# A change to a kernel

A Trainium2 kernel in raw Bass. Each change is traced through the code before it is run; then its result is given, and at the end why.

## The inputs

From the reference program:

~~~python
kernel_name = 'mk_decoder_postln_d1_seqx_r4_7f59ad'
~~~

The reference program's inputs, by name, type and shape:

~~~text
x: float32 [1, 2048, 256]
ctx_1024: float32 [1, 1601, 256]
itok_BxS_8_8191: int32 [1, 2048]
itok_BxS2_1_8191: int32 [1, 1601]
mask_BxSxS2_if1: int32 [1, 2048, 1601]
L0_attn_W_in: float32 [1024, 256]
L0_attn_conv_w: float32 [512, 4]
L0_attn_conv_b: float32 [512]
L0_attn_W_x: float32 [48, 512]
L0_attn_W_dt: float32 [512, 16]
L0_attn_dt_bias: float32 [512]
L0_attn_A_log: float32 [512, 16]
L0_attn_D_skip: float32 [512]
L0_attn_W_out: float32 [256, 512]
L0_xattn_W_q: float32 [256, 256]
L0_xattn_W_k: float32 [256, 256]
L0_xattn_W_v: float32 [256, 256]
L0_xattn_W_o: float32 [256, 256]
L0_ffn_wf: float32 [256, 256]
L0_ffn_uf: float32 [256, 256]
L0_ffn_bf: float32 [256]
L0_ffn_wi: float32 [256, 256]
L0_ffn_ui: float32 [256, 256]
L0_ffn_bi: float32 [256]
L0_ffn_wc: float32 [256, 256]
L0_ffn_uc: float32 [256, 256]
L0_ffn_bc: float32 [256]
L0_ffn_wo: float32 [256, 256]
L0_ffn_uo: float32 [256, 256]
L0_ffn_bo: float32 [256]
L0_ffn_in_c: float32 [256]
~~~

## The kernel

This version passes the check below. Parts that the changes do not touch are left out, as marked.

~~~python
import concourse.bass as bass
from concourse import mybir
from contextlib import ExitStack
F32 = mybir.dt.float32
BF16 = mybir.dt.bfloat16
I32 = mybir.dt.int32
ALU = mybir.AluOpType
ACT = mybir.ActivationFunctionType
AX = mybir.AxisListType
P = 128
L = 2048
D = 256
# ... lines 13 to 15 left out
TAPS = 4
S2 = 1601
H = 16
HD = D // H
CH = 512
NC = L // CH
LT = CH // P
DB = DI // P
DK = D // P
KT = (S2 + P - 1) // P
KLAST = S2 - (KT - 1) * P
HG = 4
G = H // HG
# ... lines 29 to 38 left out
def wait_alone(eng, sem, value, passed):
    eng.wait_ge(sem, value)
    eng.sem_inc(passed, 1)
def keys_values(nc, io, keep, scratch):
    with ExitStack() as ctx:
# ... lines 44 to 65 left out
        with nc.Block() as block:
            @block.sync
            def _(sp):
# ... lines 69 to 83 left out
            def _(pool):
# ... lines 85 to 88 left out
            def _(pe):
# ... lines 90 to 96 left out
                for t in range(KT):
                    rows = P if t < KT - 1 else KLAST
# ... lines 99 to 106 left out
            def second(act, u):
# ... lines 108 to 110 left out
                act.copy(kpart[:, m, 1, lo:lo + w], krest[:, m, lo:lo + w]).then_inc(k2_done, 1)
            @block.scalar
            def _(act):
                for u, (m, n) in enumerate(units):
                    lo, w = cuts[n]
                    act.wait_ge(k_done, u + 1)
                    act.copy(kpart[:, m, 0, lo:lo + w], ps[u][:, 0:w]).then_inc(k1_done, 1)
# ... lines 118 to 120 left out
                for t in range(KT):
                    rows = P if t < KT - 1 else KLAST
                    act.wait_ge(v_done, t + 1)
                    act.copy(V1[0:rows, t, :, 0:HD],
                             ps[t % 8][0:rows, 0:D].rearrange("p (h e) -> p h e", h=H)).then_inc(v_out, 1)
            @block.vector
            def _(dve):
# ... lines 128 to 140 left out
                dve.tensor_reduce(pmax[:], posf[:], AX.X, ALU.max).then_inc(bias_step, 1)
# ... lines 142 to 151 left out
def ssm_inputs(nc, io, keep, ssm, scratch):
    with ExitStack() as ctx:
# ... lines 154 to 184 left out
        with nc.Block() as block:
            @block.sync
            def _(sp):
# ... lines 188 to 197 left out
                with nc.allow_non_contiguous_dma(reason="512 values once"):
# ... lines 199 to 212 left out
            def _(pe):
# ... lines 214 to 265 left out
            def _(act):
# ... lines 267 to 272 left out
                def proj_out(c):
                    for m in range(DB):
# ... lines 275 to 279 left out
                        act.copy(proj[:, c % 2, m, HALO:], ps[j % 4][:]).then_inc(s["inproj_out"], 1)
# ... lines 281 to 287 left out
                def duT_out(c):
                    for t in range(LT):
                        b = bank()
                        act.copy(duT[:, LT * c + t, :], b[:]).then_inc(s["ring_out"], 1)
# ... lines 292 to 295 left out
                for c in range(NC):
# ... lines 297 to 311 left out
                    act.copy(xdbc[:], ps[4][0:R + 2 * NS, :]).then_inc(s["xdbc_out"], 1)
# ... lines 313 to 325 left out
            def _(pool):
# ... lines 327 to 334 left out
            def _(dve):
# ... lines 336 to 338 left out
                for c in range(NC):
# ... lines 340 to 342 left out
                    for k in reversed(range(TAPS)):
                        for m in range(DB):
                            step = TAPS * DB * c + DB * (TAPS - 1 - k) + m
# ... lines 346 to 350 left out
                            else:
                                dve.wait_ge(s["conv_step"], step - DB + 1)
# ... lines 353 to 374 left out
def ssm_scan(nc, io, keep, ssm, scratch):
    with ExitStack() as ctx:
# ... lines 377 to 399 left out
        with nc.Block() as block:
# ... lines 401 to 404 left out
            def _(sp):
# ... lines 406 to 415 left out
            def _(pool):
# ... lines 417 to 427 left out
            def _(act):
                def body(n):
                    for c in range(NC):
                        for t in range(LT):
# ... lines 432 to 434 left out
                            act.mul(bT[:, c % 2, t, :], duT[:, LT * c + t, :],
                                    bc[:, LT * c + t, bass.ds(n + BN, 1)]).then_inc(bT_set, 1)
                        for d in range(DB):
                            act.activation(dA[:, c % 2, d, :], delta[:, d, c * CH:(c + 1) * CH], ACT.Exp,
                                           scale=A[:, d, bass.ds(n, 1)]).then_inc(dA_set, 1)
                looped(act, body)
            @block.tensor
            def _(pe):
# ... lines 443 to 462 left out
                def body(n):
                    for c in range(NC):
# ... lines 465 to 467 left out
                        elif not (isinstance(n, int) and n == 0):
# ... lines 469 to 472 left out
            def _(dve):
                dve.memset(y[:], 0.0).then_inc(y_zero, 1)
                dve.wait_ge(y_zero, 1)
                def add_up(n, c, t):
                    dve.wait_ge(h_in, after(n, c, t + 1))
                    dve.scalar_tensor_tensor(y[:, LT * c + t, :], hps[t][:], bc[:, LT * c + t, bass.ds(n + CN, 1)],
# ... lines 479 to 508 left out
                dve.tensor_reduce(keep["zeros"][:], macc[:], AX.X, ALU.add).then_inc(m_cnt, 1)
class Norm:
    def __init__(self, nc, ctx, name):
# ... lines 512 to 515 left out
        self.step = ctx.enter_context(nc.semaphore(name + "_step"))
        self.root = ctx.enter_context(nc.semaphore(name + "_root"))
        self.steps = 2 * LT + 2
    def vector(self, dve, c, r, out, ready, inc):
        base = self.steps * c
        dve.wait_ge(*ready)
        for t in range(LT):
            dve.bn_stats(self.stats[:, t, :], r(t)).then_inc(self.step, 1)
        for t in range(LT):
            dve.wait_ge(self.step, base + t + 1)
            dve.bn_aggr(self.mv[:, t, :], self.stats[:, t, :]).then_inc(self.step, 1)
        dve.wait_ge(self.step, base + 2 * LT)
        dve.tensor_scalar(self.std[:], self.mv[:, :, 1], EPS, None, ALU.add).then_inc(self.step, 1)
        dve.wait_ge(self.root, c + 1)
        dve.reciprocal(self.std[:], self.std[:]).then_inc(self.step, 1)
        dve.wait_ge(self.step, base + 2 * LT + 2)
# ... lines 532 to 534 left out
    def scalar(self, act, c):
        act.wait_ge(self.step, self.steps * c + 2 * LT + 1)
        act.activation(self.std[:], self.std[:], ACT.Sqrt).then_inc(self.root, 1)
def ssm_output(nc, io, keep, scratch):
    with ExitStack() as ctx:
# ... lines 540 to 564 left out
        with nc.Block() as block:
            @block.sync
            def _(sp):
# ... lines 568 to 576 left out
                with nc.allow_non_contiguous_dma(reason="512 values once"):
# ... lines 578 to 595 left out
            def _(pe):
# ... lines 597 to 637 left out
            def _(act):
                for c in range(NC):
                    norm.scalar(act, c)
                    for k in range(DK):
# ... lines 642 to 644 left out
                        act.copy(x1T[:, k, :], ps[6 + k][:]).then_inc(s["x1T_done"], 1)
                    for m in range(DK):
# ... lines 647 to 653 left out
                        act.copy(qpart[:, c % 2, m, 0, :], qs[:, m, :]).then_inc(s["q1_done"], 1)
                    for m in range(DK):
                        act.wait_ge(s["qrest_done"], DK * c + m + 1)
                        act.copy(qpart[:, c % 2, m, 1, :], qrest[:, m, :]).then_inc(s["q2_done"], 1)
            @block.vector
            def _(dve):
# ... lines 660 to 699 left out
def attention(nc, io, keep, scratch, X):
    with ExitStack() as ctx:
# ... lines 702 to 705 left out
        pX = ctx.enter_context(nc.psum_tensor("pv_ps", [P, CH], F32))
        Kg = [sb(f"Kg{g}", [ROWS_B, HG, S2], BF16) for g in range(G)]
        Qg = [sb(f"Qg{g}", [ROWS_B, HG, CH], BF16) for g in range(G)]
        PB = 4
        PT = sb("PT", [P, PB, HG, CH])
        NM = HG * LT
# ... lines 712 to 719 left out
        k_ld = [sem(f"K{g}_loaded") for g in range(G)]
        q_ld = [sem(f"Q{g}_loaded") for g in range(G)]
        m_ld = [sem(f"M{g}_loaded") for g in range(G)]
        names = ("mask_loaded", "rows_set", "a_done", "a_max", "half_step", "mT_done", "mT_read",
                 "m_step", "b_done", "exp_done", "pv_done", "x_out", "neg_loaded",
                 "x_started", "loads_started")
        s = {n: sem(n) for n in names}
        UA = 2 * NM
        UB = KT * HG
        NB = 3
        TB, TP, TX = 3, PB, 1
        def krows(t):
            return P if t < KT - 1 else KLAST
        with nc.Block() as block:
            def item(qc, g, per):
                return qc * (G * per) + g * per
            @block.sync
            def _(sp):
                def load_k(g):
                    for j, part in enumerate(KPART):
                        src = scratch["kd"][part, g * HG * HD:(g + 1) * HG * HD, :]
                        sp.dma_start(Kg[g][j * HD:(j + 1) * HD], src.rearrange("(h e) n -> e h n", h=HG)).then_inc(
                            k_ld[g], 16)
                    sp.dma_start(Kg[g][ONES0:ONES0 + 3], scratch["kbd"][:, g * HG:(g + 1) * HG, :]).then_inc(
                        k_ld[g], 16)
                def load_q(qc, g):
                    for j, part in enumerate(QPART):
                        src = scratch["qd"][part, g * HG * HD:(g + 1) * HG * HD, bass.ds(qc * CH, CH)]
                        sp.dma_start(Qg[g][j * HD:(j + 1) * HD], src.rearrange("(h e) n -> e h n", h=HG)).then_inc(
                            q_ld[g], 16)
                def load_mask(qc, at):
                    src = scratch["md"][bass.ds(qc * CH, CH), :].rearrange("(t p) n -> p t n", p=P)
                    sp.dma_start(MB[:, bass.ds(at, LT), :], src).then_inc(s["mask_loaded"], 16)
                def load_m(qc, g):
                    wait_alone(sp, s["m_step"], item(qc, g, 3) + 3, s["loads_started"])
# ... lines 755 to 757 left out
                sp.wait_ge(s["rows_set"], 2 * G)
# ... lines 759 to 764 left out
                for g in (2, 3):
                    load_q(0, g)
                    load_k(g)
                def chunk(qc, last):
                    if not last:
                        at = sp.snap((qc + 1) % 2 * LT)
                        wait_alone(sp, s["mask_loaded"], 16 * (qc + 1), s["loads_started"])
                    for g in range(G):
                        if not last and g == 0:
                            sp.wait_ge(s["b_done"], item(qc, g, UB) + 1)
                        if not (last and g == G - 1):
                            load_m(qc + (g + 1) // G, (g + 1) % G)
                        if not last:
                            if g == 0:
                                load_mask(qc + 1, at)
                            wait_alone(sp, s["b_done"], item(qc, g, UB) + UB, s["loads_started"])
                            load_q(qc + 1, g)
                with sp.Fori(0, NC - 1) as qc:
                    chunk(qc, False)
                chunk(NC - 1, True)
            @block.gpsimd
            def _(pool):
                for g in range(G):
                    pool.memset(Kg[g][ONES0:], 1.0).then_inc(s["rows_set"], 1)
                    pool.memset(Qg[g][ONES0:], 1.0).then_inc(s["rows_set"], 1)
            @block.tensor
            def _(pe):
                def max_unit(qc, g, a, masked):
                    hh, t, hf = a // (2 * LT), a // 2 % LT, a % 2
                    if a == 0:
                        pe.wait_ge(q_ld[g], qc * (16 * NPAIR) + 16 * NPAIR)
                        pe.wait_ge(k_ld[g], 16 * (NPAIR + 1))
                        if masked:
                            pe.wait_ge(s["mask_loaded"], qc * 16 + 16)
                    if not (isinstance(qc, int) and qc == 0 and g == 0 and a < 2):
                        pe.wait_ge(s["a_max"], item(qc, g, UA) + a - 1)
                    for j in range(2):
                        lo = MSTEP * (2 * hf + j)
                        out = pA[a % 2][:, j, 0:MW]
                        mm = pe.matmul(out, Qg[g][0:ROWS_A, hh, t * P:(t + 1) * P], Kg[g][0:ROWS_A, hh, lo:lo + MW],
                                       start=True, stop=not masked)
                        if masked:
                            mm = pe.matmul(out, negI[:], MB[:, bass.ds((qc % 2) * LT + t, 1), lo:lo + MW],
                                           start=False, stop=True)
                    mm.then_inc(s["a_done"], 1)
                def max_rows(qc, g):
                    pe.wait_ge(s["half_step"], item(qc, g, 3) + 3)
                    pe.transpose(pA[0][0:NM, 0, 0:P], nmax[:, g % 2, :], keep["ident"][:]).then_inc(s["mT_done"], 1)
                def exp_unit(qc, g, t, hh, masked):
                    b = t * HG + hh
                    if b == 0:
                        pe.wait_ge(m_ld[g], qc * 48 + 48)
                    back = NB if b >= NB else {0: 1, 1: 3, 2: 2}[b]
                    pe.wait_ge(s["exp_done"], item(qc, g, UB) + (b - back + 1 if b >= NB else 1 - back) + TB)
                    out = pB[b % NB][0:krows(t)]
                    mm = pe.matmul(out, Kg[g][:, hh, t * P:t * P + krows(t)], Qg[g][:, hh, :],
                                   start=True, stop=not masked)
                    if masked:
                        for qt in range(LT):
                            mm = pe.matmul(out[:, qt * P:(qt + 1) * P],
                                           MB[:, bass.ds((qc % 2) * LT + qt, 1), t * P:t * P + krows(t)], negI[:],
                                           start=False, stop=(qt == LT - 1))
                    mm.then_inc(s["b_done"], 1)
                def values(qc, g, t):
                    pe.wait_ge(s["exp_done"], item(qc, g, UB) + HG * (t + 1) + TB)
                    if t == 0:
                        pe.wait_ge(s["x_out"], item(qc, g, 1) + TX)
                    for hh in range(HG):
                        mm = pe.matmul(pX[2 * HD * hh:2 * HD * (hh + 1), :],
                                       V1[0:krows(t), t, g * HG + hh, :],
                                       PT[0:krows(t), (KT * g + t) % PB, hh, :],
                                       start=(t == 0), stop=(t == KT - 1), skip_group_check=True)
                    mm.then_inc(s["pv_done"], 1)
                def chunk(qc, last, masked):
                    nc.disable_value_cache = masked
                    for g in range(G):
                        run(qc, g, last, masked)
                    nc.disable_value_cache = False
                def run(qc, g, last, masked):
                    qa, ga = qc + (g + 2) // G, (g + 2) % G
# ... lines 845 to 870 stand in the diff
                    max_rows(0, 0)
                    pe.wait_ge(s["mT_read"], 1)
                    for a in range(UA):
                        max_unit(0, 1, a, masked)
                pe.wait_ge(s["neg_loaded"], 16)
                zeros = pe.value_load(keep["flag"][0:1, 0:1], min_val=0, max_val=1)
                with pe.If(zeros > 0):
                    start(True)
                with pe.Else():
                    start(False)
                with pe.Fori(0, NC - 1) as qc:
                    with pe.If(zeros > 0):
                        chunk(qc, False, True)
                    with pe.Else():
                        chunk(qc, False, False)
                with pe.If(zeros > 0):
                    chunk(NC - 1, True, True)
                with pe.Else():
                    chunk(NC - 1, True, False)
# ... lines 890 to 895 stand in the diff
                            b = t * HG + hh
                            act.wait_ge(s["b_done"], item(qc, g, UB) + b + 1)
                            if hh == 0:
# ... lines 899 to 906 stand in the diff
            @block.vector
            def _(dve):
                dve.sem_inc(s["x_out"], TX)
                dve.sem_inc(s["pv_done"], TP)
                def maxima(qc, g, lo, hi):
                    for a in range(lo, hi):
                        dve.wait_ge(s["a_done"], item(qc, g, UA) + a + 1)
                        if a == 0 and not (isinstance(qc, int) and qc == 0 and g < 2):
                            dve.wait_ge(s["half_step"], item(qc, g, 3) - 3)
                        dve.tensor_reduce(half[:, g % 2, a // 2, a % 2:a % 2 + 1], pA[a % 2][:, :, 0:MW], AX.XY,
                                          ALU.max, negate=True).then_inc(s["a_max"], 1)
                def both(qc, g):
                    dve.wait_ge(s["a_max"], item(qc, g, UA) + UA)
                    if not (isinstance(qc, int) and qc == 0 and g < 2):
                        dve.wait_ge(s["mT_done"], item(qc, g, 1) - 1)
                    dve.tensor_reduce(nmax[:, g % 2, :], half[:, g % 2], AX.X, ALU.min).then_inc(s["half_step"], 1)
                    dve.wait_ge(s["half_step"], item(qc, g, 3) + 1)
                    dve.tensor_scalar(allm[:, g % 2, :], nmax[:, g % 2, :], MASKED / 2, 3e38, ALU.is_gt,
                                      ALU.mult).then_inc(s["half_step"], 1)
                    dve.wait_ge(s["half_step"], item(qc, g, 3) + 2)
                    dve.scalar_tensor_tensor(nmax[:, g % 2, :], allm[:, g % 2, :], 3e38, nmax[:, g % 2, :],
                                             ALU.mult, ALU.add).then_inc(s["half_step"], 1)
                def split(qc, g):
                    pm = pA[0][0:NM, 0, 0:P]
                    part = mpart[:, g % 2]
                    rest = mrest[:, g % 2, :]
                    at = item(qc, g, 3)
                    dve.wait_ge(s["mT_done"], item(qc, g, 1) + 1)
                    if isinstance(qc, int) and qc == 0 and g < 2:
                        pass
                    elif g >= 2:
                        dve.wait_ge(m_ld[g - 2], qc * 48 + 48)
                    else:
                        dve.wait_ge(m_ld[g + 2], qc * 48)
                    dve.tensor_copy(part[:, 0, :], pm).then_inc(s["m_step"], 1)
                    dve.wait_ge(s["m_step"], at + 1)
                    dve.tensor_tensor(rest, pm, part[:, 0, :], ALU.subtract).then_inc(s["mT_read"], 1)
                    dve.wait_ge(s["mT_read"], item(qc, g, 1) + 1)
                    dve.tensor_copy(part[:, 1, :], rest).then_inc(s["m_step"], 1)
                    dve.wait_ge(s["m_step"], at + 2)
                    dve.tensor_tensor(part[:, 2, :], rest, part[:, 1, :], ALU.subtract).then_inc(s["m_step"], 1)
                def run(qc, g, last):
                    qa, ga = qc + (g + 2) // G, (g + 2) % G
                    ahead = not (last and g >= G - 2)
                    if ahead:
                        maxima(qa, ga, 0, 4)
                    if not (last and g == G - 1):
                        split(qc + (g + 1) // G, (g + 1) % G)
                    if ahead:
                        maxima(qa, ga, 4, UA)
                        both(qa, ga)
                maxima(0, 0, 0, UA)
                both(0, 0)
                split(0, 0)
                maxima(0, 1, 0, UA)
                both(0, 1)
                with dve.Fori(0, NC - 1) as qc:
                    for g in range(G):
                        run(qc, g, False)
                for g in range(G):
                    run(NC - 1, g, True)
def tail(nc, io, keep, scratch, X, out):
    with ExitStack() as ctx:
        sb = lambda n, s, t=F32: ctx.enter_context(nc.sbuf_tensor(n, s, t))
        sem = lambda n: ctx.enter_context(nc.semaphore(n))
        ps = [ctx.enter_context(nc.psum_tensor(f"t_ps{i}", [P, 512], F32)) for i in range(8)]
        sel = sb("sel", [P, P])
        wo = sb("wo", [P, G, D])
        gates = ("f", "i", "c")
        w = {g: sb(f"ffn_w{g}", [P, DK, D]) for g in (*gates, "o")}
        uw = {g: sb(f"ffn_u{g}", [P, DK, D]) for g in (*gates, "o")}
        gb = sb("gb", [P, 3, DK])
        bo = sb("bo", [1, D])
        onerow = sb("onerow", [1, P])
        c0 = sb("c0", [P, DK])
        x1 = sb("x1r", [P, 2, LT, D])
        rec = sb("rec", [P, 2, CH])
        on = sb("on", [P, G, CH])
        r2 = sb("r2", [P, LT, D])
        x2 = sb("x2", [P, 2, LT, D])
# ... lines 987 to 990 left out
        hh = sb("hh", [P, LT, D])
# ... lines 992 to 1002 left out
        with nc.Block() as block:
            @block.sync
            def _(sp):
# ... lines 1006 to 1011 left out
                with nc.allow_non_contiguous_dma(reason="256 values once"):
# ... lines 1013 to 1031 left out
            def _(pool):
                pool.memset(onerow[:], 1.0).then_inc(s["row_set"], 1)
            @block.tensor
            def _(pe):
# ... lines 1036 to 1043 left out
                def sums(c):
                    for g in range(G):
                        j = G * c + g
                        if j >= 2:
                            pe.wait_ge(s["den_done"], j - 1)
                        pe.matmul(ps[j % 2][:], sel[:], X[:, g, c * CH:(c + 1) * CH], start=True,
                                  stop=True).then_inc(s["sum_done"], 1)
                sums(0)
                for c in range(NC):
                    pe.wait_ge(s["on_done"], G * (c + 1))
                    for t in range(LT):
                        if c and t % 2 == 0:
                            pe.wait_ge(s["r_done"], 2 * (c - 1) + t // 2 + 1)
                        for g in range(G):
                            mm = pe.matmul(ps[2 + t // 2][:, (t % 2) * D:(t % 2 + 1) * D],
                                           on[:, g, t * P:(t + 1) * P], wo[:, g, :], start=(g == 0),
                                           stop=(g == G - 1))
# ... lines 1061 to 1072 left out
                    for j, g in enumerate(gates):
                        for m in range(DK):
# ... lines 1075 to 1077 left out
                            elif r == 0:
# ... lines 1079 to 1092 left out
            def _(act):
                act.wait_ge(s["gb_set"], 1)
                for c in range(NC):
                    norm2.scalar(act, c)
                    for k in range(DK):
# ... lines 1098 to 1100 left out
                        act.copy(x2T[:, k, :], ps[4 + k][:]).then_inc(s["x2T_done"], 1)
# ... lines 1102 to 1109 left out
                    for i in range(2):
# ... lines 1111 to 1113 left out
                        act.activation(hh[:, 2 * i:2 * i + 2, :], ps[4 + i][:].rearrange("p (t n) -> p t n", t=2),
# ... lines 1115 to 1117 left out
            def _(dve):
# ... lines 1119 to 1122 left out
                def divide(c):
                    for g in range(G):
                        j = G * c + g
# ... lines 1126 to 1135 left out
                        dve.tensor_tensor(on[:, g, :], X[:, g, c * CH:(c + 1) * CH], rec[:, j % 2, :],
                                          ALU.mult).then_inc(s["on_done"], 1)
                divide(0)
                for c in range(NC):
# ... lines 1140 to 1158 left out
                    for m in range(DK):
                        last = dve.scalar_tensor_tensor(cs[:, m, :], act_g["f"][:, m, :], c0[:, m:m + 1], ig[:, m, :],
# ... lines 1161 to 1163 left out
                    dve.tensor_tensor(hh[:], hh[:], x2[:, c % 2], ALU.add).then_inc(s["r3_done"], 1)
                    if c >= 2:
                        dve.wait_ge(st[c % 2], 16 * (c // 2))
                    norm3.vector(dve, c, lambda t: hh[:, t, :], lambda t: res[:, c % 2, t, :],
                                 (s["r3_done"], c + 1), s["res_done"])
def program(nc, io, out):
# ... lines 1170 to 1174 left out
    with ExitStack() as ctx:
        keep = {
            "ident": ctx.enter_context(nc.sbuf_tensor("ident", [P, P], F32)),
            "V1": ctx.enter_context(nc.sbuf_tensor("V1", [P, KT, H, 2 * HD], F32)),
            "zeros": ctx.enter_context(nc.sbuf_tensor("zeros", [P, 1], F32)),
            "flag": ctx.enter_context(nc.sbuf_tensor("flag", [1, 1], I32)),
        }
        keys_values(nc, io, keep, scratch)
        with nc.sbuf_tensor("y", [P, L // P, DI], F32) as y:
# ... lines 1184 to 1191 left out
        with nc.sbuf_tensor("X", [P, G, L], F32) as X:
            attention(nc, io, keep, scratch, X)
            tail(nc, io, keep, scratch, X, out)
def kernel(**inputs):
# ... lines 1196 to 1200 left out
    wo_rows = np.zeros((G, P, D), np.float32)
    woT = g["L0_xattn_W_o"].T
    for h in range(H):
        wo_rows[h // HG, 2 * HD * (h % HG):2 * HD * (h % HG) + HD] = woT[h * HD:(h + 1) * HD]
    sel = np.zeros((P, P), np.float32)
    for h in range(HG):
# ... lines 1207 to 1233 left out
~~~

## The check

Each version is built for the chip and then run in the instruction-level simulator with its race detector on. The run must end, and the outputs must be finite and agree with the reference within bounds. A version can fail by a data race, a semaphore race, a deadlock, NaN or inf, wrong values, a read of memory that it has not written, or a refusal by the build. The simulator fills memory that was never written with NaN and refuses most reads of bytes that still belong to an earlier tile.

## Change 1, to the kernel above

~~~diff
--- before.py
+++ after.py
@@ -845,26 +845,29 @@
                     ahead = not (last and g >= G - 2)
                     a = 0
                     for t in range(KT):
-                        for hh in range(HG):
-                            exp_unit(qc, g, t, hh, masked)
-                        if ahead:
-                            for _ in range(2):
+                        hh = 0
+                        for step in "EMEVEMEM":
+                            if step == "E":
+                                exp_unit(qc, g, t, hh, masked)
+                                hh += 1
+                            elif step == "M" and ahead and a * KT < (t + 1) * UA:
                                 if a == 4:
                                     pe.wait_ge(s["mT_read"], item(qc, g, 1) + 2)
                                 max_unit(qa, ga, a, masked)
                                 a += 1
+                            elif step == "V" and t >= 2:
+                                values(qc, g, t - 2)
+                            elif step == "V" and g > 0:
+                                values(qc, g - 1, KT - 2 + t)
                         if t == 1 and not (last and g == G - 1):
                             if ahead:
                                 pe.wait_ge(s["a_max"], item(qa, ga, UA) + 3)
                             max_rows(qc + (g + 1) // G, (g + 1) % G)
-                        if t >= 2:
-                            values(qc, g, t - 2)
-                    for t in (KT - 2, KT - 1):
-                        for _ in range(3):
-                            if ahead:
-                                max_unit(qa, ga, a, masked)
-                                a += 1
-                        values(qc, g, t)
+                    if ahead:
+                        assert a == UA
+                    if g == G - 1:
+                        for t in (KT - 2, KT - 1):
+                            values(qc, g, t)
                 def start(masked):
                     for a in range(UA):
                         max_unit(0, 0, a, masked)
@@ -890,6 +893,9 @@
             @block.scalar
             def _(act):
                 act.sem_inc(s["exp_done"], TB)
+                def x_from_psum(qc, g):
+                    wait_alone(act, s["pv_done"], item(qc, g, KT) + KT + TP, s["x_started"])
+                    act.copy(X[:, g, bass.ds(qc * CH, CH)], pX[:]).then_inc(s["x_out"], 1)
                 def run(qc, g):
                     for t in range(KT):
                         for hh in range(HG):
@@ -899,8 +905,10 @@
                                 act.wait_ge(s["pv_done"], item(qc, g, KT) + t - PB + 1 + TP)
                             act.activation(PT[0:krows(t), (KT * g + t) % PB, hh, :], pB[b % NB][0:krows(t)],
                                            ACT.Exp).then_inc(s["exp_done"], 1)
-                    wait_alone(act, s["pv_done"], item(qc, g, KT) + KT + TP, s["x_started"])
-                    act.copy(X[:, g, bass.ds(qc * CH, CH)], pX[:]).then_inc(s["x_out"], 1)
+                        if t == 1 and g > 0:
+                            x_from_psum(qc, g - 1)
+                    if g == G - 1:
+                        x_from_psum(qc, g)
                 with act.Fori(0, NC) as qc:
                     for g in range(G):
                         run(qc, g)
~~~

### Trace

**Step 1. The diff in order.**
- Hunk 1a, PE `run`: four `exp_unit`s then two `max_unit`s per `t` become a walk over `"EMEVEMEM"`. It touches banks `pA`, `pB`, `pX`, buffer `PT`, and semaphores `a_done`, `b_done`, `pv_done`, `mT_read`.
- Hunk 1b: a new gate on M, `a * KT < (t + 1) * UA`.
- Hunk 1c: `values` moves into the V step; the last two of group g run during group g+1, through `values(qc, g - 1, KT - 2 + t)`.
- Hunk 1d: the `t == 1` block with `max_rows` stays after the inner work; the tail loop is reduced to `g == G - 1`, with an assert on `a`.
- Hunk 2: ACT gains `x_from_psum`, holding the old wait on `pv_done` and the copy of `pX` into `X`.
- Hunk 3: ACT calls it for g-1 after `t == 1`, and for g itself only when `g == G - 1`.

**Step 2. Constants.** S2 = 1601 gives KT = 13 and KLAST = 65. HG = 4, G = 4, LT = 4, so NM = 16, UA = 32, UB = 52. PB = 4, TP = 4, TB = 3, TX = 1. The string holds four E, three M and one V.

**Step 3. How many M units run per t?** The gate is 13a < 32(t+1).
- t = 0, limit 32: a = 0 (0), 1 (13), 2 (26) all pass. Three slots, so a becomes 3.
- t = 1, limit 64: a = 3 (39) passes, a = 4 (52) passes, a = 5 (65) does not. a becomes 5.
- t = 2, limit 96: a = 5 (65), 6 (78), 7 (91) pass. a becomes 8.
- t = 12, limit 416: every a up to 31 (403) passes, and a = 32 (416) does not.

After each t the count is ceil(32(t+1)/13), whose growth never exceeds three, so the slots suffice and a ends at 32. The assert, which runs in Python while the program is being built, holds.

**Step 4. Does the early a = 4 matter?** Before the change two units per t gave a = 0, 1 at t = 0 and a = 2, 3 at t = 1; `max_rows` followed at the end of t = 1, and a = 4 came at t = 2. Now a = 4 falls in t = 1, in the second M slot, before the block `if t == 1 and not (last and g == G - 1)`. The unit a = 4 is guarded by

`if a == 4: pe.wait_ge(s["mT_read"], item(qc, g, 1) + 2)`.

At qc = 0, g = 0, `item(0, 0, 1)` is 0, so PE waits for `mT_read >= 2`.

**Step 5. Who raises `mT_read` to 2?** In the printed code only `split` does, through `dve.tensor_tensor(rest, pm, part[:, 0, :], ALU.subtract).then_inc(s["mT_read"], 1)`. The start-up `split(0, 0)` makes the value 1, which `start` awaits with `pe.wait_ge(s["mT_read"], 1)`. The next is `split(0, 1)`, called in the vector engine's `run(0, 0)`. It begins with `dve.wait_ge(s["mT_done"], item(qc, g, 1) + 1)`, that is `mT_done >= 2`.

**Step 6. Who raises `mT_done` to 2?** Only `max_rows` has `.then_inc(s["mT_done"], 1)`. `max_rows(0, 0)` in `start` makes it 1. The second is `max_rows(qc + (g + 1) // G, (g + 1) % G)`, here `max_rows(0, 1)`, in the `t == 1` block of PE's own `run(0, 0)`. It stands after the loop over steps, hence behind the a = 4 wait in PE's own program. PE cannot reach it while it waits.

The cycle is: PE waits on `mT_read` = 2, which needs `split(0, 1)`, which needs `mT_done` = 2, which needs an instruction later in PE's stream. The Trainium skill's architecture page states that each engine has its own instruction stream and program counter, and that engines synchronise only through semaphores, so nothing else can carry PE past the wait.

**Step 7. Can PE in fact arrive at that wait, or does it stop sooner?** In `run(0, 0)` at t = 0: E for b = 0 waits for `m_ld[0] >= 48`. Its loads follow `load_m` after `m_step` reaches 3, which `split(0, 0)` supplies; the SP lines that issue this first load are partly left out, but the diff does not alter them. The next E's need `exp_done` from ACT, which ACT supplies from `b_done`; at t < 4 the printed thresholds of ACT's `pv_done` wait are at most TP, which the vector engine adds at the start.

M for a = 0, 1, 2 with (qa, ga) = (0, 2) waits on `a_max` at 64 - 1, 64 and 65. The first two are met by the 64 reductions of groups 0 and 1; 65 is met by the reduction of a = 0 in `maxima(0, 2, 0, 4)`, which the vector engine runs before `split(0, 1)`. At t = 1, a = 3 waits for 66, also inside that call. V does nothing at g = 0, t < 2. So PE issues three E's of t = 1 and comes to a = 4.

**Step 8. Does any other engine break the cycle?** The vector engine finishes `maxima(0, 2, 0, 4)`, since units 0 to 3 were issued, and stops in `split(0, 1)`. ACT finishes b = 6 and waits for `b_done` of b = 7, which PE would issue later. SP sits on `m_step` for item 1 (value 6), which needs `split(0, 1)`. No engine is left that can move. The branch `masked` changes nothing, because both arms call the same `run`.

**Step 9. Could an early build or race failure come first?** New operands: none, since `x_from_psum` holds the same copy from `pX` with the same wait. The new `values(qc, g - 1, ...)` reads `PT[(KT * (g-1) + 11 + t) % PB]`. For g = 1, t = 0 that is slot 3; ACT refills slot 3 as (13 + 2) % 4 at t = 2 with threshold 13 + 2 - 4 + 1 + 4 = 16, or 12 values done beyond TP, which is `values(0, 11)` itself. So the slot is protected.

**Step 10. The `pX` handover.** `values(qc, 1, 0)` at t = 2 waits for `x_out >= 1 + TX`, which the copy of group 0 provides after t = 1 on ACT. That copy needs `pv_done >= 13 + 4`, reached by `values(0, 0, 12)`, issued in the V step of t = 1. It is ordered. These regions are in any case never reached.

**Step 11. Weighing.** The pipelined `values` and the deferred copy of `pX` hold together. The extra M unit at t = 0 puts the a = 4 wait before the `max_rows` that must feed it, and the arithmetic has no schedule in it: the first `run(0, 0)` stops for certain in t = 1. Nothing earlier in the printed lines fails. The forecast is a deadlock.

Verdict before the run: it deadlocks (chance of passing: 2 in 100).

### Result

The version deadlocked.

~~~text
DeadlockException: Deadlock detected!
simulate(): machine quiescent with 6 timeline(s) still parked — deadlock:
  Core 0: DVE waits for PE, PE waits for DVE.
  The program has branches, so an instruction said to be still to come may never run.
  Core 0: DVE is stuck at I-27928 (RegisterAlu, just before kernel.py:949): mT_done (Sem192) is 1 and must be >= 2. PE I-4150 (Matmult, kernel.py:812) adds 1 on each pass of its loop, and PE is stuck in that loop at I-22214; 13 more instructions would add to it.
  Core 0: PE is stuck at I-22214 (RegisterAlu, just before kernel.py:804): mT_read (Sem193) is 1 and must be >= 2. DVE I-27934 (TensorTensor, kernel.py:951) would add 1, but comes 3 instructions after I-27928, where DVE is stuck; 6 more instructions would add to it.
  Core 0: PL is stuck at I-28724 (EventSemaphore, just before kernel.py:1041): barrier_Pool_Activation_PE_DVE_SP_gather (Sem96) is 0 and must be >= 4. SP I-28721 (Drain, just before kernel.py:1014) would add 1, but comes 81 instructions after I-2764, where SP is stuck; 7 more instructions would add to it.
  Core 0: ACT is stuck at I-26751 (Activation, kernel.py:906): b_done (Sem195) is 7 and must be >= 8. PE I-3528 (Matmult, kernel.py:824) adds 1 on each pass of its loop, and PE is stuck in that loop at I-22214; 831 more instructions would add to it.
  Core 0: SP is stuck at I-2764 (EventSemaphore, just before kernel.py:756): m_step (Sem194) is 3 and must be >= 6. DVE I-27930 (TensorCopy, kernel.py:949) would add 1, but comes 1 instruction after I-27928, where DVE is stuck; 20 more instructions would add to it.
~~~

## Trying a fix

Steps 4 to 6 found it: PE at `kernel.py:804` has `mT_read` 1 and needs 2, DVE has `mT_done` 1 and needs 2. The repair must hold unit 4 behind `max_rows`; gating M keeps that block's place for groups without units ahead too.

~~~diff
--- before.py
+++ after.py
@@ -851,5 +851,5 @@
                                 exp_unit(qc, g, t, hh, masked)
                                 hh += 1
-                            elif step == "M" and ahead and a * KT < (t + 1) * UA:
+                            elif step == "M" and ahead and a * KT < (t + 1) * UA and (t > 1 or a < 4):
                                 if a == 4:
                                     pe.wait_ge(s["mT_read"], item(qc, g, 1) + 2)
~~~

Units 0 to 3 now precede `max_rows` and unit 4 follows it, matching the order of `maxima` and `split`. The counts become 3, 4, 7 and 10 after t = 0 to 3; 10 is the old pace, so `a` still ends at 32 and the assert holds. The main risk is a fault in the deferred `values` or the copy of `pX`, which the deadlock hid; their waits on `exp_done`, `pv_done` and `x_out` appear ordered. Chance of passing: 91 in 100.

The patched version passed the check.

The pass confirms that holding unit 4 until t = 2 cures the cycle, and that the deferred `values` and `pX` copy run clean with it; the patched version was not run on a chip. No wait is weakened. It gives up one M unit of t = 1, made up by t = 3. The "old pace" of 10 is change 1's own count; the kernel before it had 8. Calling `max_rows` just before unit 4 would be another place where there are units ahead, but group 2 of the last chunk has none and would still need its own call; this was not run.

## Why change 1 failed

The deciding rule comes from the code: a wait must not precede, on its own stream, the instruction its producer needs. Before the change, two units per t kept that order without any explicit condition; this gate, which rounds up, does not. A chip would hang too, since the Trainium skill's overview gives each engine its own instruction stream, synchronised only by semaphores (not run).

The trace in hindsight. The forecast was right. Steps 3 to 6 decided it, and they hold. The message also bears out step 7's three E's (`b_done` 7) and step 8's parked engines. Step 7 rested partly on left-out SP lines; the run got past that point, so that doubt is settled for t = 0 and early t = 1. Steps 9 and 10, on the deferred `values` and the `pX` copy, were not reached in the failing run; the patched version keeps those lines and passed.

To carry over. When work is respread over loop trips by a ratio, tabulate which trip each index lands in, and check that an index carrying a wait still comes after the same engine's instruction that the wait's producer depends on. Rounding up instead of down can move it one trip too early.
